# A change to a kernel

A Trainium2 kernel in raw Bass. Each change is traced through the code before it is run; then its result is given, and at the end why.

## The inputs

The reference program's inputs, by name, type and shape:

~~~text
x: float32 [3125, 256]
src: int32 [53125]
dst: int32 [53125]
edge_attr_3: float32 [53125, 3]
L0_gnn_W: float32 [256, 256]
L0_gnn_a_src: float32 [8, 32]
L0_gnn_a_dst: float32 [8, 32]
L0_gnn_edge_W: float32 [256, 3]
L0_gnn_edge_b: float32 [256]
L0_gnn_bias: float32 [256]
L1_gnn_W1l: float32 [256, 256]
L1_gnn_b1l: float32 [256]
L1_gnn_W1r: float32 [256, 256]
L1_gnn_W2l: float32 [256, 256]
L1_gnn_b2l: float32 [256]
L1_gnn_W2r: float32 [256, 256]
L1_gnn_W3l: float32 [256, 256]
L1_gnn_b3l: float32 [256]
L1_gnn_W3r: float32 [256, 256]
L2_gnn_W: float32 [256, 256]
L2_gnn_b: float32 [256]
L3_gnn_W0: float32 [256, 256]
L3_gnn_al0: float32 [4, 64]
L3_gnn_ar0: float32 [4, 64]
L3_gnn_b0: float32 [256]
L3_gnn_W1: float32 [256, 256]
L3_gnn_al1: float32 [4, 64]
L3_gnn_ar1: float32 [4, 64]
L3_gnn_b1: float32 [256]
~~~

## The kernel

This version passes the check below. Parts that the changes do not touch are left out, as marked.

~~~python
import concourse.bass as bass
from concourse import mybir
from contextlib import ExitStack
F32 = mybir.dt.float32
I32 = mybir.dt.int32
BF16 = mybir.dt.bfloat16
F16 = mybir.dt.float16
ALU = mybir.AluOpType
ACT = mybir.ActivationFunctionType
AX = mybir.AxisListType
N, E, D = 3125, 53125, 256
P = 128
FC = D // P
TILES = -(-E // P)
TILES += -TILES % 32
PAD_E = TILES * P
NPAD = -(-N // (5 * P)) * 5 * P
CW = 4 * P
CHUNKS = [(0, P)] + [(lo, CW) for lo in range(P, NPAD, CW)]
NCH = len(CHUNKS)
# ... lines 21 to 25 left out
TW = D + 16
T = 8
NG = TILES // T
SLOTS = T + 1
LAYERS = [("gat_edge", 8, D + 16), ("sum", 0, D), ("sum", 0, D), ("sum", 0, D), ("sum", 0, D),
          ("gat", 4, D + 8), ("gat", 4, D + 8)]
NL = len(LAYERS)
ATT = [l for l in range(NL) if LAYERS[l][0] != "sum"]
# ... lines 34 to 52 left out
TABLES_ASIDE = 16 * 4
ASIDE = 16 * 3 * 4
SUM_BUFS = 4
PENS = 3 * P + 1
TQ = TILES // 4
PARTS = 3
LANDED_BEFORE = {l: 16 * T * NG // SUM_BUFS * ATT.index(l) for l in ATT}
PACK = 4
PACKS = TILES // PACK
SPAN = 36
KEYS = ROWS * SPAN
CP = 14
NCK = -(-PACKS // CP)
CC = CP * SPAN
HQ = 5
NQ = ROWS // HQ
PACKS_OF = [min(CP, PACKS - c * CP) for c in range(NCK)]
PIECE = HQ * CC // 2
# ... lines 71 to 76 stand in the diff
    return isinstance(g, int) and g == NG - 1
def gnn_program(nc, a, out, stop):
    last_stage = NL - 1 if stop is None else stop
    ctx = ExitStack()
    with ctx:
        def sb(name, shape, dt=F32):
            return ctx.enter_context(nc.sbuf_tensor(name, shape, dt))
        def sem(name):
            return ctx.enter_context(nc.semaphore(name))
        xT = sb("xT", [P, FC, NPAD])
        rT = sb("rT", [P, FC, NPAD])
        acc = sb("acc", [P, FC, WIDE])
        den = sb("den", [9, WIDE])
        inv = sb("inv", [9, 2, CW])
        std = sb("std", [P, 2, 8])
        floor = sb("floor", [9, 1])
        norm = sb("norm", [P, NPAD])
        w_table = [sb(f"w_table{s}", [P, FC, TW if s in (0, 5, 6) else D]) for s in range(NL)]
# ... lines 95 to 97 left out
        w_enc = sb("w_enc", [4 * PARTS * PARTS, D], BF16)
# ... lines 99 to 109 left out
        src_idx = sb("src_idx", [P, TILES], I32)
        dst_idx = sb("dst_idx", [P, TILES], I32)
        base = sb("base", [P, NG], I32)
        last = sb("last", [1, NG], I32)
        windows = sb("windows", [1, NG], I32)
        local = sb("local", [P, TILES])
# ... lines 116 to 118 left out
        off = sb("off", [P, TILES])
        in_row = sb("in_row", [P, TILES])
        lo_of = sb("lo_of", [P, TILES], F16)
        iota16 = sb("iota16", [P, KEYS], F16)
        more_upto = sb("more_upto", [P, PACKS])
        more_before = sb("more_before", [P, PACKS])
        more_total = sb("more_total", [P, 1], I32)
        more_at = sb("more_at", [P, 16])
        rows = sb("rows", [P, 4 * T * TW])
        spread = sb("spread", [P, ROWS * P])
        attr_all = spread[:, 0:2 * T * P]
        high_rows = spread[:, 2 * T * P:3 * T * P].bitcast(BF16)
        high_row = high_rows.rearrange("p (h e) -> p h e", h=2)
        near = sb("near", [P, 2, T, 4 * PARTS], BF16)
        split = sb("split", [P, 2, 4, 4 * PARTS], BF16)
        left = sb("left", [P, 2, 4, 4])
        gat_pen_row = sb("gat_pen_row", [1, SEGS * 2 * 4 * SLOTS])
        edge_pen_row = sb("edge_pen_row", [1, 4 * 8 * SLOTS])
        perm = sb("perm", [33, 2, 4, SLOTS])
        edge_perm = sb("edge_perm", [65, 2, 8, SLOTS])
        tile_base = sb("tile_base", [1, TILES], I32)
        edge_turned = attr_all.rearrange("p (b t e) -> p b t e", b=2, t=T)
        low = rT[:, :, :].rearrange("p f n -> p (f n)")
# ... lines 142 to 150 stand in the diff
        w_edge_rest = early[0:4, 4608:4608 + D]
        w_edge_part = early[0:4, 4608 + D:4608 + D + PARTS * D // 2].bitcast(BF16).rearrange("p (k n) -> p k n", k=PARTS)
        turned_hot = attr_all[:, 0:T * P].bitcast(BF16).rearrange("p (b t e) -> p b t e", b=2, t=T)
        gat_hot = [attr_all[:, T * P:2 * T * P].rearrange("p (t n) -> p t n", t=T),
                   w_roots[:, 0:T * P].rearrange("p (t n) -> p t n", t=T)]
        gat_sums = w_roots[:, T * P:T * P + 2 * (D + 4)].rearrange("p (b d) -> p b d", b=2)
        near_all = norm[:, 0:TILES * 2 * PARTS].bitcast(BF16).rearrange("p (t w) -> p t w", t=TILES)
        near_of_tile = rows[0:TQ, 2 * T * TW:2 * T * TW + 2 * P * 4 * PARTS].bitcast(BF16).rearrange("p (j w) -> p j w", j=4)
        xp = [low[:, k * ROWS * P:(k + 1) * ROWS * P].bitcast(BF16).rearrange("p (t d) -> p t d", t=ROWS) for k in range(2)]
        xp.append(spread[:, :].bitcast(BF16).rearrange("p (t d) -> p t d", t=ROWS))
        ring = [rows[:, q * PIECE:(q + 1) * PIECE].bitcast(F16).rearrange("p (h c) -> p h c", h=HQ) for q in range(NQ)]
        adj_stage = [x[:, 0:ROWS * CC // 2].bitcast(F16).rearrange("p (h c) -> p h c", h=ROWS) for x in (low, early)]
        key_hot = [norm[:, k * KEYS // 2:(k + 1) * KEYS // 2].bitcast(F16) for k in range(KEY_BUFS - 1)]
        key_hot.append(spread[:, 2 * T * P:2 * T * P + KEYS // 2].bitcast(F16))
        src_tile = spread[:, 2560:2560 + TILES].bitcast(I32)
        key = spread[:, 2560:2560 + TILES]
        whole = spread[:, 2560 + TILES:2560 + TILES + PACKS].bitcast(I32)
        lo_hot = [spread[:, b * LO_TILES * P // 2:(b + 1) * LO_TILES * P // 2].bitcast(F16).rearrange("p (t n) -> p t n", t=LO_TILES)
# ... lines 169 to 194 left out
        def tb(w, b):
            at = 4 * FC * CW + CW + b * 4 * w
            return rows[:, at:at + 4 * w].rearrange("p (k w) -> p k w", k=4)
        dst_by_group = rT[0:NG, 0, 0:T * P].bitcast(I32)
        in_tile = rT[0:NG, 0, T * P:T * P + T * P // 2].bitcast(BF16)
        first_of_tile = rT[0:NG, 0, 2 * T * P + 16:2 * T * P + 24].bitcast(I32)
# ... lines 201 to 203 left out
        ps = ctx.enter_context(nc.psum_tensor("ps", [P, 8, 512], F32))
        h_ps = ps[:, 0:2, 0:TW]
# ... lines 206 to 218 left out
        gat_ex_ps = [ps[:, 1, b * 4 * T:(b + 1) * 4 * T].rearrange("p (t h) -> p t h", t=T) for b in range(2)]
        gat_max_ps = ps[0:32, 1, 128:256]
        gat_ps = [ps[:, 2 + b, 0:D] for b in range(2)]
        gat_den_ps = [ps[0:4, 2 + b, D:D + P] for b in range(2)]
        edge_den_ps = [ps[0:9, 2 + b, D:D + P] for b in range(2)]
        gat_node_ps = [ps[:, 6 + b, 0:D + 4] for b in range(2)]
        edge_node_ps = [ps[:, 6 + b, 0:TW] for b in range(2)]
        tables = {l: nc.dram_tensor(f"table{l}", (NPAD, LAYERS[l][2]), F32, kind="Internal").ap() for l in ATT}
        scores = {l: nc.dram_tensor(f"scores{l}", (NPAD, 4 * PARTS), BF16, kind="Internal").ap() for l in (5, 6)}
        in_tiles = nc.dram_tensor("in_tiles", (NG, T * P), BF16, kind="Internal").ap()
        attr_parts = nc.dram_tensor("attr_parts", (4 * PARTS * PARTS, PAD_E), BF16, kind="Internal").ap()
        w_edge_parts = nc.dram_tensor("w_edge_parts", (PARTS, 4, D), BF16, kind="Internal").ap()
        pen_ends = nc.dram_tensor("pen_ends", (2, TILES), F32, kind="Internal").ap()
        adjacency = nc.dram_tensor("adjacency", (NCK * NQ * P, HQ * CC), F16, kind="Internal").ap()
        inverse_degrees = nc.dram_tensor("inverse_degrees", (1, NPAD), F32, kind="Internal").ap()
        pen_rows = nc.dram_tensor("pen_rows", (TILES, PENS), F32, kind="Internal").ap()
        loaded = sem("loaded")
# ... lines 236 to 246 stand in the diff
        seg_landed = [sem("seg_landed0"), sem("seg_landed1")]
        gat_seg_landed = [sem(f"gat_seg_landed{j}") for j in range(SEGS)]
        seg_free = sem("seg_free")
        tables_ready = sem("tables_ready")
        aside = sem("aside")
        tables_aside = sem("tables_aside")
        indices_loaded = sem("indices_loaded")
        acc_cleared = sem("acc_cleared")
        attr_split = sem("attr_split")
        turned_hot_ready = sem("turned_hot_ready")
        er_ready = sem("er_ready")
        msg_ready = sem("msg_ready")
        split_step = sem("split_step")
        split_ready = sem("split_ready")
        near_gathered = sem("near_gathered")
        near_turned = sem("near_turned")
        near_held = sem("near_held")
        near_copied = sem("near_copied")
        enc_ready = sem("enc_ready")
        enc_copied = sem("enc_copied")
# ... lines 267 to 315 left out
        key_used = sem("key_used")
# ... lines 317 to 328 left out
        class Steps:
# ... lines 330 to 341 left out
            def wait(self, at):
                self.eng.wait_ge(self.s, at)
# ... lines 344 to 349 left out
        def wait_alone(eng, s, value):
            eng.wait_ge(s, value)
            eng.sem_inc(passed, 1)
        def pair_loop(eng, step):
            for par in range(2):
                step(par, 0, par)
            with eng.Fori(1, NG // 2 - 1) as i:
                for par in range(2):
                    step(2 * i + par, i, par)
            for par in range(2):
                step(NG - 2 + par, NG // 2 - 1, par)
        class Turns:
# ... lines 362 to 364 left out
            def now(self):
                return self.eng.snap(self.reg, min_val=0, max_val=NL * (NG + PACKS + N // P + 1))
# ... lines 367 to 379 left out
        def tables_stored(eng, c):
            if c >= 0 and c // NCH in SUMS:
                eng.wait_ge(parts_ready, c - NCH + 1)
            elif c >= 0:
                eng.wait_ge(stored[c % 2], STORES[c + 1][c % 2])
        def layer_done(eng, l):
            if l in ATT:
                eng.wait_ge(added, NG * (ATT.index(l) + 1) + 1)
                eng.wait_ge(windows_done, NG * (ATT.index(l) + 1))
            else:
                eng.wait_ge(layer_added, l)
        def store_tables(sp, s):
            last = s == last_stage
            for i, (lo, n) in enumerate(CHUNKS):
# ... lines 394 to 396 left out
                to = out if last else tables[s + 1]
# ... lines 398 to 405 left out
        def src_rows(l, par):
            W = LAYERS[l][2]
            at = par * T * TW
            return rows[:, at:at + T * W].rearrange("p (t w) -> p t w", t=T)
# ... lines 410 to 415 left out
        def gat_loop(eng, step, chain=None, per=0):
            def alone(g):
                step(g, g // SUM_BUFS, g % SUM_BUFS)
                if chain:
                    chain.flat()
            for g in range(SUM_BUFS):
                alone(g)
            body = 2 * SUM_BUFS
            with eng.Fori(0, NG // body - 1) as i:
                if chain:
                    chain.enter(i, 2 * per)
                for j in range(body):
                    step(body * i + SUM_BUFS + j, 2 * i + 1 + j // SUM_BUFS, j % SUM_BUFS)
                if chain:
                    chain.leave(NG // body - 1)
            for g in range(NG - body, NG):
                alone(g)
        def tables_landed(eng, l, par, h):
            if l == 0:
                eng.wait_ge(seg_landed[par], SEG_LOADS[l] * (h + 1))
            else:
                eng.wait_ge(gat_seg_landed[par], SEG_LOADS[l] * (NG // SEGS * (l - 5) + h + 1))
        def next_group(j, h, ahead):
            return (j + ahead) % SUM_BUFS, h + (j + ahead) // SUM_BUFS
        def pair_of(j, h):
            return j % 2, 2 * h + j // 2
        def edge_pe(pe, l, turns, sum_turns):
            mm = nc.tensor.matmul
            H = 8
            TH = T * H
            HS = H * SLOTS
            pe.wait_ge(row_out, ROWS * (l + 1))
            pe.wait_ge(tables_aside, TABLES_ASIDE)
            pe.wait_ge(aside, ASIDE + 16)
            def encode(m, j, h, q):
                par, turn = pair_of(j, h)
                if q == 0:
                    pe.wait_ge(attr_landed[par], 16 * (turn + 1))
                if not (q == 0 and isinstance(m, int) and m == 0):
                    pe.wait_ge(enc_copied, 4 * m + q)
                for i in range(2):
                    k = 2 * q + i
# ... lines 458 to 463 stand in the diff
                pe.wait_ge(span_landed[q], 32 * (m + 1))
                if not (q == 0 and isinstance(m, int) and m == 0):
                    pe.wait_ge(prod_ready, 4 * m + q)
                for i in range(2):
                    k = 2 * q + i
                    ins = mm(ps[:, i, 0:TW], edge_turned[:, par, k, :], spans[:, k, :], start=True, stop=True)
                ins.then_inc(h_ready, 1)
            def turn_scores(n):
                if not (isinstance(n, int) and n == 0):
                    pe.wait_ge(resc_copied, n)
                wait_alone(pe, al_ready, n + 1)
                nc.tensor.transpose(alT_ps[0:TH, :], al3[:, 0:TH], ident[:, :]).then_inc(alT_ready, 1)
            def edges(n):
                wait_alone(pe, scans_ready, n + 1)
                for j, ends in ((0, fwd[0:TH + 1, P - 1:P]), (1, bwd[0:TH + 1, 0:1])):
                    ins = mm(edge_ps[:, j * HS:(j + 1) * HS], ends, edge_perm[:, j, :, :].rearrange("p h s -> p (h s)"),
                             start=True, stop=True)
# ... lines 481 to 494 left out
            def sum_tiles(par, b, ks):
                for k in ks:
                    ins = mm(edge_node_ps[par], edge_hot[par][:, k, :], src_rows(l, b)[:, k, 0:TW],
# ... lines 498 to 522 left out
            def step(g, h, j):
                n = None if is_last(g) else g + 1
                m = None if n is None or is_last(n) else n + 1
                of_m = (m, *next_group(j, h, 2))
# ... lines 527 to 569 left out
        def adjacency_pe(pe):
            mm = nc.tensor.matmul
            pe.wait_ge(row_out, ROWS)
            for j in range(PACKS):
                if j >= 4:
                    pe.wait_ge(adj_copied, 2 * (j - 3))
                for k in range(PACK):
# ... lines 577 to 581 left out
                    for h, (at, end) in enumerate(HALVES):
                        ins = mm(adj_ps[j % 4][:, h, 0:(end - at) * SPAN], lo, hot[:, at * SPAN:end * SPAN],
                                 start=k == 0, stop=k == PACK - 1)
                    ins.then_inc(key_used, 1)
            pe.wait_ge(adj_copied, 2 * PACKS)
        def sum_pe(pe, l, turns, sum_turns):
            mm = nc.tensor.matmul
            pe.wait_ge(row_out, ROWS * (l + 1))
            for c in range(NCK):
# ... lines 591 to 593 left out
                for q in range(NQ):
# ... lines 595 to 597 left out
                    for i in range(HQ):
                        t = HQ * q + i
                        for f in range(FC):
                            for k in range(PARTS):
                                ins = mm(chunk_ps[c % 2][:, f, 0:width], xp[k][:, t, f * P:(f + 1) * P], ring[q][:, i, 0:width],
                                         start=t == 0 and k == 0, stop=t == ROWS - 1 and k == PARTS - 1)
                    ins.then_inc(piece_used, 1)
            def window(w):
                pe.wait_ge(more_ready, turns.now() + 1)
                for k in range(PACK):
                    for h, (at, end) in enumerate(HALVES):
                        ins = mm(more_adj_ps[:, h, 0:(end - at) * SPAN], more_lo_hot[:, k, :], more_key_hot[:, k, at * SPAN:end * SPAN],
# ... lines 610 to 613 left out
                for t in range(ROWS):
                    for f in range(FC):
                        for k in range(PARTS):
                            ins = mm(more_ps[:, f, :], xp[k][:, t, f * P:(f + 1) * P], of_tile[:, t, :],
                                     start=t == 0 and k == 0, stop=t == ROWS - 1 and k == PARTS - 1)
# ... lines 619 to 622 left out
        def gat_pe(pe, l, turns, sum_turns):
# ... lines 624 to 626 left out
            ag, gl = NG * ATT.index(l), NG * (l - 5)
            pe.wait_ge(row_out, ROWS * (l + 1))
            def spread_scores(n, j, h):
# ... lines 630 to 632 left out
                for k in range(T):
                    for part in range(PARTS):
                        ins = mm(er_ps[:, k * H:(k + 1) * H], turned_hot[:, par, k, :],
                                 near[:, par, k, part * H:(part + 1) * H], start=part == 0, stop=part == PARTS - 1)
# ... lines 637 to 688 left out
            def step(g, h, j):
# ... lines 690 to 693 left out
                if n is not None:
                    edges(n)
                    if not is_last(n):
                        spread_scores(n + 1, *next_group(j, h, 2))
# ... lines 698 to 707 left out
            for j in range(4):
                if j > 1:
                    pe.wait_ge(near_held, 4 * (l - 5) + j - 1)
                for w in range(4 * PARTS):
                    ins = mm(near_ps[j % 2][:, w // 4, w % 4, :], near_of_tile[:, j, :].rearrange("p (n w) -> p n w", w=4 * PARTS)[:, :, w],
# ... lines 713 to 723 left out
        def node_pe(pe, s):
# ... lines 725 to 740 left out
            def factors(i):
# ... lines 742 to 746 left out
                elif i > 0:
# ... lines 748 to 828 left out
        def edge_act(act, l):
# ... lines 830 to 846 left out
            def encoded(m, q):
                at = 4 * m + q
                act.wait_ge(enc_ready, at + 1)
                if not (isinstance(at, int) and at < 2):
                    act.wait_ge(prod_ready, at - 1)
                nc.scalar.activation(enc[:, q % 2, :, :].rearrange("p t (h d) -> p t h d", h=H)[:, :, :, 1:HEAD],
                                     enc_ps.rearrange("p t (h d) -> p t h d", h=H), ACT.Relu).then_inc(enc_copied, 1)
# ... lines 854 to 863 left out
            def node_sums_out(g, j):
                act.wait_ge(node_ready, g + 1)
                nc.scalar.activation(edge_sums[:, j % 2, 0:D].rearrange("p (h d) -> p h d", h=H),
                                     edge_node_ps[j % 2][:, H:TW].rearrange("p (h d) -> p h d", h=H)[:, :, 1:HEAD], ACT.Copy)
                nc.scalar.activation(edge_sums[:, j % 2, D:D + 9], edge_node_ps[j % 2][:, 0:9], ACT.Copy).then_inc(node_copied, 1)
            def step(g, h, j):
                n = None if is_last(g) else g + 1
                m = None if n is None or is_last(n) else n + 1
                b = (j + 1) % SUM_BUFS
# ... lines 873 to 888 left out
            nc.scalar.activation(enc.rearrange("p b t (h d) -> p (b t h) d", h=H)[:, :, 0:1], unit[:, :].unsqueeze(2).broadcast_to([P, 4 * H, 1]), ACT.Copy)
# ... lines 890 to 898 left out
        def gat_act(act, l):
            H = 4
            TH = T * H
            ag, gl = NG * ATT.index(l), NG * (l - 5)
# ... lines 903 to 921 left out
            def step(g, h, j):
# ... lines 923 to 928 left out
                if not is_last(g):
                    weights(g + 1, (j + 1) % SUM_BUFS)
# ... lines 931 to 940 left out
        def adjacency_act(act):
            act.wait_ge(tables_aside, TABLES_ASIDE)
            for j in range(PACKS):
# ... lines 944 to 948 left out
                act.wait_ge(key_used, PACK * (j + 1))
# ... lines 950 to 953 left out
        def node_act(act, s):
# ... lines 955 to 969 left out
            def middle(i):
# ... lines 971 to 974 left out
                if s == 3:
                    ins = nc.scalar.activation(norm[:, lo:lo + n], norm[:, lo:lo + n], ACT.Sqrt)
# ... lines 977 to 1013 left out
                    middle(x + 1)
                    if x >= 2:
                        rows_out(x - 2, 1)
            else:
                for i in range(NCH):
                    roots_out(i)
                    rows_out(i, 0)
                    middle(i + 1)
                    rows_out(i, 1)
        def edge_dve(dve, l, ch, turns, sum_turns):
            V = nc.vector
            H = 8
            TH = T * H
            HS = H * SLOTS
            node_reg = dve.alloc_register(f"node{l}")
            grid = lambda x: x[:, 0:TH].rearrange("p (t h) -> p t h", h=H)
            def turned_hots(x, j, h):
                par, turn = pair_of(j, h)
# ... lines 1032 to 1042 stand in the diff
                dve.wait_ge(prod_ready, 4 * m + q + 1)
                V.tensor_reduce(grid(al)[:, 2 * q:2 * q + 2, :], prod[:, q % 2, :, :].rearrange("p t (h d) -> p t h d", h=H),
                                AX.X, ALU.add).then_inc(reduced, 1)
            def edge_scores(n, b, h):
                dve.wait_ge(reduced, 4 * n + 4)
                rows_landed(dve, l, b, h)
                ch.then(V.tensor_tensor(grid(al), grid(al), src_rows(l, b)[:, :, 0:H], ALU.add))
                V.scalar_tensor_tensor(al3[:, 0:TH], al[:, 0:TH], 0.2, al[:, 0:TH], ALU.mult, ALU.max).then_inc(al_ready, 1)
            def scans(n, j, h):
                par, turn = pair_of(j, h)
                tables_landed(dve, l, par, turn)
                dve.wait_ge(alT_ready, n + 1)
                aT, pn = alT_ps[0:TH, :], pens[0:TH, par, 0:P + 1]
                V.tensor_tensor_scan(fwd[0:TH, :], pn[:, 0:P], aT, -BIG, ALU.add, ALU.max)
                V.tensor_tensor_scan(bwd[0:TH, ::-1], pn[:, 1:P + 1][:, ::-1], aT[:, ::-1], -BIG, ALU.add,
                                     ALU.max).then_inc(scans_ready, 1)
            def carry(n, par):
                dve.wait_ge(last_ready, n + 1)
# ... lines 1061 to 1080 left out
            def messages(g, b, half):
# ... lines 1082 to 1084 left out
                z = x[:, :, H:TW].rearrange("p t (h d) -> p t h d", h=H)[:, :, :, 1:HEAD]
                V.tensor_tensor(z, z, x[:, :, 0:H].unsqueeze(3).broadcast_to([P, 4, H, D // H]), ALU.mult).then_inc(msg_ready, 1)
            def rescale_node(g, par):
# ... lines 1088 to 1093 left out
                V.tensor_tensor(col, col, resc_f[par][:, :].unsqueeze(2), ALU.mult)
                dcol = den[0:H, bass.ds(node, 1)]
                V.tensor_tensor(dcol, dcol, resc_h[par][0:H, :], ALU.mult).then_inc(rescaled, 1)
# ... lines 1097 to 1101 left out
            def add_group(g, par):
# ... lines 1103 to 1107 left out
                def window(w):
# ... lines 1109 to 1115 left out
                    V.tensor_copy(edge_sums[:, par, 0:D].rearrange("p (h d) -> p h d", h=H),
                                  edge_node_ps[par][:, H:TW].rearrange("p (h d) -> p h d", h=H)[:, :, 1:HEAD])
# ... lines 1118 to 1126 left out
            def step(g, h, j):
                n = None if is_last(g) else g + 1
                m = None if n is None or is_last(n) else n + 1
                of_n, of_x = next_group(j, h, 1), next_group(j, h, 3)
# ... lines 1131 to 1135 left out
                if m is not None:
                    products(m, 0)
                if n is not None:
                    edge_scores(n, *of_n)
                messages(g, j, 1)
                if m is not None:
                    reductions(m, 0)
                if n is not None:
                    scans(n, *of_n)
                if m is not None:
                    products(m, 1)
                if n is not None:
                    carry(n, of_n[0] % 2)
                if m is not None:
                    reductions(m, 1)
                    products(m, 2)
                if n is not None:
                    maxima(n, of_n[0] % 2)
                if m is not None:
# ... lines 1155 to 1161 stand in the diff
            V.memset(bwd[TH:TH + 1, :], 1.0)
            ch.then(V.memset(edge_row, 0.0))
            ch.then(V.memset(edge_row[:, 0, :, 0:1], -BIG))
# ... lines 1165 to 1171 stand in the diff
            products(1, 0)
            edge_scores(0, 0, 0)
            reductions(1, 0)
            scans(0, 0, 0)
            products(1, 1)
            carry(0, 0)
            reductions(1, 1)
# ... lines 1179 to 1185 stand in the diff
            add_group(NG - 1, 1)
        def adjacency_dve(dve):
            V = nc.vector
            def lo_hots(b):
                if b > 1:
                    dve.wait_ge(key_used, LO_TILES * (b - 1))
                V.tensor_tensor(lo_hot[b % 2], iota16[:, 0:P].unsqueeze(1).broadcast_to([P, LO_TILES, P]),
                                lo_of[:, b * LO_TILES:(b + 1) * LO_TILES].unsqueeze(2).broadcast_to([P, LO_TILES, P]),
                                ALU.is_equal).then_inc(lo_made, 1)
            lo_hots(0)
            for t in range(TILES):
                if t % LO_TILES == LO_TILES // 2 and t // LO_TILES + 1 < TILES // LO_TILES:
                    lo_hots(t // LO_TILES + 1)
                if t >= KEY_BUFS:
                    dve.wait_ge(key_used, t - KEY_BUFS + 1)
                V.tensor_scalar(key_hot[t % KEY_BUFS], iota16[:, :], key[:, t:t + 1], None, ALU.is_equal).then_inc(key_made, 1)
        def sum_dve(dve, l, turns, sum_turns, more_turns):
# ... lines 1203 to 1212 left out
            def weigh(j, node):
# ... lines 1214 to 1216 left out
                V.tensor_tensor(weighed[j % 3], sums(j), norm[:, bass.ds(node, SPAN)].unsqueeze(1).broadcast_to([P, FC, SPAN]),
                                ALU.mult).then_inc(window_weighed, 1)
# ... lines 1219 to 1237 left out
            def window(w):
# ... lines 1239 to 1250 left out
                turn, back, keys = more_at[:, 2:3], more_at[:, 3:4], more_at[:, 4:8]
                early_by, late_by = more_at[:, 8:12], more_at[:, 12:16]
                then(V.tensor_tensor(turn, of_w, more_before[:, bass.ds(j, 1)], ALU.subtract))
                then(V.tensor_scalar(back, turn, -float(SPAN), None, ALU.mult))
                then(V.tensor_scalar(keys, off[:, bass.ds(j * PACK, PACK)], back, None, ALU.add))
                V.tensor_scalar(early_by, keys, 0.0, 4.0 * KEYS, ALU.is_lt, ALU.mult)
                then(V.tensor_scalar(late_by, keys, float(SPAN), float(KEYS), ALU.is_ge, ALU.mult))
# ... lines 1258 to 1260 left out
                then(V.scalar_tensor_tensor(at_of, turn, float(SPAN), pack[:, bass.ds(j, 1)], ALU.mult, ALU.add))
# ... lines 1262 to 1265 left out
                at = V.value_load(at_of[0:1, :], min_val=0, max_val=N)
# ... lines 1267 to 1272 left out
                win = acc[:, :, bass.ds(at, SPAN)]
                if mean:
                    then(V.tensor_tensor(weighed[0], more_ps, norm[:, bass.ds(at, SPAN)].unsqueeze(1).broadcast_to([P, FC, SPAN]), ALU.mult))
# ... lines 1276 to 1284 left out
        def gat_dve(dve, l, ch, turns, sum_turns):
# ... lines 1286 to 1289 left out
            ag, gl = NG * ATT.index(l), NG * (l - 5)
# ... lines 1291 to 1296 left out
            def edge_scores(n, b, h):
# ... lines 1298 to 1300 left out
                V.scalar_tensor_tensor(al3[:, 0:TH], al[:, 0:TH], 0.2, al[:, 0:TH], ALU.mult, ALU.max).then_inc(al_ready, 1)
# ... lines 1302 to 1318 left out
            def maxima(n, at):
# ... lines 1320 to 1322 left out
                for j, into in ((0, gat_max_ps), (1, segmax[0:TH, :])):
                    ch.then(V.scalar_tensor_tensor(into, gat_pens[at][0:TH, P + 1 + j * P:2 * P + 1 + j * P],
# ... lines 1325 to 1329 left out
            def messages(g, b, half):
# ... lines 1331 to 1333 left out
                V.tensor_tensor(x[:, :, 0:D].rearrange("p t (h d) -> p t h d", h=H), x[:, :, 0:D].rearrange("p t (h d) -> p t h d", h=H),
                                gat_ex_ps[b % 2][:, 4 * half:4 * half + 4, :].unsqueeze(3).broadcast_to([P, 4, H, D // H]), ALU.mult).then_inc(msg_ready, 1)
            def rescale_node(g, par):
# ... lines 1337 to 1340 left out
                V.tensor_tensor(col, col, gat_resc_ps.unsqueeze(2), ALU.mult)
                dcol = den[0:H, bass.ds(node, 1)]
                V.tensor_tensor(dcol, dcol, resc_h[par][0:H, :], ALU.mult).then_inc(rescaled, 1)
# ... lines 1344 to 1371 left out
            def step(g, h, j):
                n = None if is_last(g) else g + 1
                b, hn = next_group(j, h, 1)
# ... lines 1375 to 1379 left out
                if n is not None:
                    scans(n, b)
                    if not is_last(n):
                        turned_hots(n + 1, *next_group(j, h, 2))
# ... lines 1384 to 1403 left out
            add_group(NG - 1, 1)
        def node_dve(dve, s, ch):
# ... lines 1406 to 1409 left out
            rows_of = slice(0, 9 if s == 0 else LAYERS[s][1])
# ... lines 1411 to 1416 left out
            def reciprocals(i):
# ... lines 1418 to 1420 left out
                x = inv[rows_of, i % 2, 0:n]
                if s == 0 and i > 1:
                    dve.wait_ge(deg_held[i % 2], 16 * (i // 2))
                ch.then(V.tensor_scalar(x, den[rows_of, lo:lo + n], floor[rows_of, :] if s == 0 else 1e-30, None, ALU.max))
                V.reciprocal(x, x).then_inc(inv_ready, 1)
            def inputs(i):
# ... lines 1427 to 1434 left out
                if s in ATT:
                    ch.then(V.tensor_tensor(x, acc[:, :, lo:lo + n], ps[:, 0:FC, 0:n], ALU.mult))
# ... lines 1437 to 1444 left out
                elif s == 3:
                    V.tensor_scalar(norm[:, lo:lo + n], ps[:, 0, 0:n], 1.0, None, ALU.add).then_inc(to_act, 1)
                    V.tensor_tensor(x, acc[:, :, lo:lo + n], xT[:, :, lo:lo + n], ALU.add).then_inc(v_ready, 1)
                else:
                    V.tensor_tensor(x, acc[:, :, lo:lo + n], both(norm[:, lo:lo + n]), ALU.mult).then_inc(to_act, 1)
# ... lines 1450 to 1466 left out
            def diagonals(i):
# ... lines 1468 to 1471 left out
                V.scalar_tensor_tensor(diag[:, 0:n].rearrange("p (k n) -> p k n", k=nk),
                                       ident[:, :].unsqueeze(1).broadcast_to([P, nk, P]), float(D),
                                       std[:, i % 2, 4:4 + nk].unsqueeze(2).broadcast_to([P, nk, P]),
                                       ALU.mult, ALU.mult).then_inc(diag_ready, 1)
            def normed(i):
# ... lines 1477 to 1479 left out
                ins = V.tensor_tensor(x, u[i % 2][:, :, 0:n], both(ps[:, 2, 0:n]), ALU.mult)
                if s == 3 and not last:
# ... lines 1482 to 1484 left out
                    ins = V.tensor_tensor(scaled[i % 2][:, :, 0:n], x, both(norm[:, lo:lo + n]), ALU.mult)
                ins.then_inc(st_ready, 1)
            def inverse_root(i):
                if s == 3:
                    lo, n = CHUNKS[i]
                    dve.wait_ge(from_act, fb + i + 1)
                    ch.then(V.reciprocal(norm[:, lo:lo + n], norm[:, lo:lo + n]))
# ... lines 1492 to 1509 left out
            elif s == 5:
# ... lines 1511 to 1527 left out
        def _(sp):
# ... lines 1529 to 1534 left out
            for n, s in enumerate((0, 5, 6)):
                sp.dma_start(part[n][:, :, 0:D], a[f"w_out{s}"].rearrange("(k p) i -> p k i", p=P)).then_inc(score_loaded[min(n, 1)], 16)
                sp.dma_start(part[n][:, 0, D:D + 4], a[f"score_cols{s}"]).then_inc(score_loaded[min(n, 1)], 16)
                if s == 0:
                    for k in range(FC):
                        sp.dma_start(w_table[0][:, k, 8:TW].rearrange("p (h d) -> p h d", h=8)[:, :, 1:HEAD],
# ... lines 1541 to 1544 left out
            load_index(dst_idx[:, :], a["dst_idx"])
# ... lines 1546 to 1566 left out
            for k in range(PARTS):
                for j in range(PARTS):
                    at = 4 * (PARTS * k + j)
                    sp.dma_start(attr_parts[at:at + 4, :].rearrange("c (b n) -> (c b) n", n=ATTR), attr_part[:, k, :]).then_inc(aside, 16)
# ... lines 1571 to 1573 left out
            sp.dma_start(w_enc[:, :], w_edge_parts.rearrange("k c d -> (k c) d").unsqueeze(0).broadcast_to([PARTS, PARTS * 4, D])
# ... lines 1575 to 1581 left out
            def inverses_out():
# ... lines 1583 to 1587 left out
                sp.dma_start(norm[:, :], inverse_degrees[0:1, :].partition_broadcast(P)).then_inc(norm_loaded, 16)
            def load_adjacency(l):
                for c in range(NCK):
                    for q in range(NQ):
                        at = NQ * c + q
                        if c > 0:
                            sp.wait_ge(piece_used, NQ * NCK * (l - 1) + at - NQ + 1)
                        elif q < 3:
                            sp.wait_ge(row_ready, ROWS * (l + 1))
                        else:
                            sp.wait_ge(parts_ready, NCH * l)
                        made, to = adjacency[at * P:(at + 1) * P, :], ring[q].rearrange("p h c -> p (h c)")
                        if PACKS_OF[c] < CP:
                            made = made.rearrange("p (h c) -> p h c", h=HQ)[:, :, 0:PACKS_OF[c] * SPAN]
                            to = ring[q][:, :, 0:PACKS_OF[c] * SPAN]
                        sp.dma_start(to, made).then_inc(piece_landed[q], 16)
            def high_of(x, par):
                sp.dma_start(high_row[:, par, :], in_tiles[bass.ds(x, 1), :].partition_broadcast(P)).then_inc(high_landed[par], 16)
            def edge_tables(x, h, par):
                early = isinstance(x, int) and x < 2
                if isinstance(x, int) and x == 0:
                    high_of(0, 0)
                    high_of(1, 1)
                elif not is_last(x):
                    sp.wait_ge(edge_turned_ready, x)
                    high_of(x + 1, 1 - par)
                if not early:
                    sp.wait_ge(enc_ready, 4 * x - 4)
# ... lines 1616 to 1624 stand in the diff
                sp.wait_ge(seg_free, x + 1)
                sp.dma_start(pens[0:T * 8, par, :], pen_rows[bass.ds(x * T, T), :].unsqueeze(1).broadcast_to([T, 8, PENS])
                             ).then_inc(seg_landed[par], 16)
                for j in range(2):
                    at = (2 * par + j) * 8 * SLOTS
                    sp.dma_start(edge_pen_row[0:1, at:at + 8 * SLOTS].rearrange("o (h s) -> o h s", h=8)[:, :, 1 - j:SLOTS - j],
                                 pen_ends[j:j + 1, bass.ds(x * T, T)].unsqueeze(1).broadcast_to([1, 8, T])
                                 ).then_inc(seg_landed[par], 16)
            for l in ATT:
                if l >= n_edge_layers:
                    break
                kind, H, _ = LAYERS[l]
                def seg(g, j, l=l, H=H):
                    done = NG * ATT.index(l) + 2
                    sp.wait_ge(seg_free, done if isinstance(g, int) else done - SEGS + g + 1)
                    sp.dma_start(gat_high[j], in_tiles[bass.ds(g, 1), :].partition_broadcast(P)).then_inc(gat_seg_landed[j], 16)
                    sp.dma_start(gat_pens[j][0:T * H, :],
                                 pen_rows[bass.ds(g * T, T), :].unsqueeze(1).broadcast_to([T, H, PENS])).then_inc(gat_seg_landed[j], 16)
                    for k in range(2):
                        at = (2 * j + k) * H * SLOTS
                        sp.dma_start(gat_pen_row[0:1, at:at + H * SLOTS].rearrange("o (h s) -> o h s", h=H)[:, :, 1 - k:SLOTS - k],
# ... lines 1646 to 1655 left out
                else:
# ... lines 1657 to 1661 left out
                    with sp.Fori(1, NG // SEGS) as i:
# ... lines 1663 to 1667 left out
        def _(pool):
# ... lines 1669 to 1676 left out
            def band(x, pattern, base, mult, width, base2=None):
                one_left.then(nc.gpsimd.memset(x, 1.0))
                one_left.then(nc.gpsimd.affine_select(out=x, in_=x, compare_op=ALU.is_ge, fill=0.0,
                                                      base=base, pattern=pattern, channel_multiplier=mult))
                one_left.then(nc.gpsimd.affine_select(out=x, in_=x, compare_op=ALU.is_ge, fill=0.0, base=width - 1 - base,
                                                      pattern=[[-s, n] for s, n in pattern], channel_multiplier=-mult))
# ... lines 1683 to 1691 left out
            for rest, part_of in ((attr_rest, attr_part), (w_edge_rest, w_edge_part)):
                for k in range(PARTS):
                    splitting.then(nc.gpsimd.tensor_copy(part_of[:, k, :], rest))
                    if k < PARTS - 1:
                        splitting.then(nc.gpsimd.tensor_tensor(rest, rest, part_of[:, k, :], ALU.subtract))
            pool.sem_inc(attr_split, 1)
            def split_rows(l):
                for i, (lo, n) in enumerate(CHUNKS):
                    nk, b, at = n // P, (NCH * l + i) % 2, lo // P
                    wait_alone(pool, row_out, ROWS * l + at + nk)
                    x = tb(D, b)[:, 0:nk, :]
                    to = [xp[k][:, at:at + nk, :] for k in range(PARTS)]
# ... lines 1704 to 1713 left out
                    splitting.then(nc.gpsimd.tensor_copy(to[:, :, 0:4], er))
                    splitting.then(nc.gpsimd.tensor_tensor(rest[:, 0, :, :], er, to[:, :, 0:4], ALU.subtract))
                    splitting.then(nc.gpsimd.tensor_copy(to[:, :, 4:8], rest[:, 0, :, :]))
                    splitting.then(nc.gpsimd.tensor_tensor(rest[:, 1, :, :], rest[:, 0, :, :], to[:, :, 4:8], ALU.subtract))
                    nc.gpsimd.tensor_copy(to[:, :, 8:12], rest[:, 1, :, :]).then_inc(split_ready, 1)
            for l in range(n_edge_layers):
                kind = LAYERS[l][0]
                if kind == "sum":
                    split_rows(l)
                    continue
                ag = NG * ATT.index(l)
                if kind == "gat":
                    split_scores(l)
                for c in (NCH * (l + 1) - 2, NCH * (l + 1) - 1):
                    tables_stored(pool, c)
                if kind == "gat":
                    for j in range(4):
# ... lines 1731 to 1736 stand in the diff
                        wait_alone(pool, near_turned, 4 * (l - 4))
                    if l == 0 and g == SUM_BUFS:
                        wait_alone(pool, adj_stored[1], ADJ_STORED)
                        nc.gpsimd.memset(acc[:, :, :], 0.0).then_inc(acc_cleared, 1)
                    if g >= SUM_BUFS:
                        wait_alone(pool, rows_free, ag + g - SUM_BUFS + 1)
                    for k in range(T):
                        if kind == "gat" and g > 0 and k == T // 2:
                            wait_alone(pool, er_ready, NG * (l - 5) + g)
                        pool.indirect_dma_start(
                            src_rows(l, par)[:, k, :], None, tables[l][:, :],
                            bass.IndirectOffsetOnAxis(ap=src_idx[:, g * T + k:g * T + k + 1], axis=0)
# ... lines 1749 to 1754 stand in the diff
            pe.wait_ge(consts, CONSTS)
            def score_weights(n, cols, m):
                for k in range(FC):
                    ins = mm(ps[:, m, 0:cols] if n == 0 else ps[:, 1 + n, m * cols:(m + 1) * cols],
                             part[n][:, k, m * P:(m + 1) * P], st[:, k, n * 16:n * 16 + cols], start=k == 0, stop=k == 1)
                return ins
            pe.wait_ge(score_loaded[0], 64)
            pe.wait_ge(built, 1)
            for m in range(FC):
                ins = score_weights(0, 16, m)
            ins.then_inc(built_pe, 1)
            pe.wait_ge(score_loaded[1], 64)
            pe.wait_ge(built, 2)
            for n in (1, 2):
                for m in range(FC):
                    ins = score_weights(n, 8, m)
            ins.then_inc(built_pe, 1)
# ... lines 1772 to 1781 left out
        def _(act):
# ... lines 1783 to 1786 left out
            for l in range(n_edge_layers):
                if LAYERS[l][0] == "gat_edge":
                    edge_act(act, l)
                elif LAYERS[l][0] == "gat":
# ... lines 1791 to 1793 left out
        def _(dve):
# ... lines 1795 to 1803 left out
            def score_columns(n, H):
                for j in range(2):
                    for k in range(FC):
                        ins = V.tensor_scalar(st[:, k, 16 * n + j * H:16 * n + (j + 1) * H], head_col[H][:, k, :],
                                              part[n][:, 0, D + 2 * j + k:D + 2 * j + k + 1], None, ALU.mult)
# ... lines 1809 to 1815 left out
            for m in range(FC):
                V.tensor_copy(w_table[0][:, m, 0:8], ps[:, m, 0:8])
                ins = V.tensor_copy(w_table[0][:, m, 8:TW].rearrange("p (h d) -> p h d", h=8)[:, :, 0:1], ps[:, m, 8:16].unsqueeze(2))
# ... lines 1819 to 1822 left out
            V.tensor_tensor(by_group(local), by_group(dst_idx), base[:, :].unsqueeze(2).broadcast_to([P, NG, T]), ALU.subtract)
# ... lines 1824 to 1829 left out
            V.scalar_tensor_tensor(lo_of[:, :], src_tile, -float(P), src_idx[:, :], ALU.mult, ALU.add)
            ch.then(V.tensor_tensor(by_pack(off), by_pack(dst_idx), pack[:, :].unsqueeze(2).broadcast_to([P, PACKS, PACK]), ALU.subtract))
            ch.then(V.scalar_tensor_tensor(in_row[:, :], src_tile, float(SPAN), off[:, :], ALU.mult, ALU.add))
            ch.then(V.tensor_scalar(key[:, :], off[:, :], float(SPAN), float(KEYS), ALU.is_ge, ALU.mult))
# ... lines 1834 to 1836 left out
            ch.then(V.tensor_scalar(whole, more_upto[:, :], 1.0 / SPAN, None, ALU.mult))
            ch.then(V.tensor_copy(more_before[:, :], whole))
            ch.then(V.scalar_tensor_tensor(more_upto[:, :], more_before[:, :], -float(SPAN), more_upto[:, :], ALU.mult, ALU.add))
# ... lines 1840 to 1847 left out
            V.tensor_tensor(of_tile(in_tile), of_tile(dst_by_group), first_of_tile.unsqueeze(2).broadcast_to([NG, T, P]), ALU.subtract)
            V.tensor_scalar(tile_at[:, :].unsqueeze(2), seg_of_tile[:, :, 1:2], NPAD - P, 4 * PARTS, ALU.min, ALU.mult)
            V.tensor_scalar(tile_base[:, :], dst_idx[0:1, :], NPAD - P, None, ALU.min)
            for at, x, y in ((0, slice(1, P + 2), slice(0, P + 1)), (P + 1, slice(1, P + 1), slice(0, 1)),
                             (2 * P + 1, slice(1, P + 1), slice(P + 1, P + 2))):
                a, b = seg_of_tile[:, :, x], seg_of_tile[:, :, y]
                ins = V.tensor_tensor(pens_of_tile[:, :, at:at + a.shape[2]], a, b.broadcast_to(list(a.shape)), ALU.not_equal)
# ... lines 1855 to 1862 left out
            V.tensor_scalar(ends_of_tile, ends_of_tile, -BIG, None, ALU.mult)
            ch.then(V.tensor_scalar(pens_of_tile, pens_of_tile, -BIG, None, ALU.mult))
# ... lines 1865 to 1878 left out
            for l in range(n_edge_layers):
# ... lines 1880 to 1882 left out
                elif LAYERS[l][0] == "gat":
# ... lines 1884 to 1889 left out
INS = (["xT", "src_idx", "dst_idx", "base_row", "biases", "w_edge", "attrT"] + [f"w_table{s}" for s in range(NL)]
       + ["w_root1", "w_root2", "w_root3"] + [f"{n}{s}" for s in (0, 5, 6) for n in ("w_out", "score_cols")]
       + ["dst_groups", "dst_seg", "last_row", "pack_row", "last_pack_row"])
def lay_out(x, src, dst, edge_attr_3, **w):
# ... lines 1894 to 1900 left out
    o["src_idx"] = src_p.reshape(TILES, P).T
    o["dst_idx"] = dst_p[1:-1].reshape(TILES, P).T
# ... lines 1903 to 1906 left out
    o["dst_groups"] = dst_p[1:-1].reshape(NG, T * P)
    seg = np.stack([dst_p[t * P:t * P + P + 2] for t in range(TILES)])
    o["dst_seg"] = seg
    attr = np.asarray(edge_attr_3)
    o["attrT"] = np.zeros((4, PAD_E), attr.dtype)
    o["attrT"][:3, :E] = attr.T
# ... lines 1913 to 1943 left out
~~~

## The check

Each version is built for the chip and then run in the instruction-level simulator with its race detector on. The run must end, and the outputs must be finite and agree with the reference within bounds. A version can fail by a data race, a semaphore race, a deadlock, NaN or inf, wrong values, a read of memory that it has not written, or a refusal by the build. The simulator fills memory that was never written with NaN and refuses most reads of bytes that still belong to an earlier tile.

## Change 1, to the kernel above

~~~diff
--- before.py
+++ after.py
@@ -71,6 +71,7 @@
 HALVES = ((0, 13), (13, ROWS))
 KEY_BUFS = 8
 LO_TILES = 16
+SPREAD = 3
 ADJ_STORED = 16 * NCK // 2
 MORE_STEPS = 11
 def is_last(g):
@@ -142,9 +143,10 @@
         edge_hot = [low[:, b * T * P:(b + 1) * T * P].rearrange("p (t n) -> p t n", t=T) for b in range(2)]
         edge_sums = low[:, 2 * T * P:2 * T * P + 2 * (9 + D)].rearrange("p (b d) -> p b d", b=2)
         spans = low[:, 2592:2592 + T * TW].rearrange("p (t w) -> p t w", t=T)
+        target = norm[:, 2080:2080 + 4 * TW].rearrange("p (b t w) -> p b t w", b=2, t=2)
         enc = low[:, 4768:4768 + 4 * 8 * HEAD].rearrange("p (b t d) -> p b t d", b=2, t=2)
         prod = norm[:, 0:4 * 8 * HEAD].rearrange("p (b t d) -> p b t d", b=2, t=2)
-        attr = norm[0:4 * PARTS * PARTS, 1280:1280 + T * P].bitcast(BF16).rearrange("p (b e) -> p b e", b=2)
+        attr = norm[0:4 * PARTS * PARTS, 1056:1056 + T * P].bitcast(BF16).rearrange("p (b e) -> p b e", b=2)
         early = acc[:, :, :].rearrange("p f n -> p (f n)")
         attr_rest = early[:, 0:ATTR]
         attr_part = early[:, ATTR:ATTR + PARTS * ATTR // 2].bitcast(BF16).rearrange("p (k n) -> p k n", k=PARTS)
@@ -236,11 +238,12 @@
         consts = sem("consts")
         built = sem("built")
         src_landed = [sem(f"src_landed{b}") for b in range(SUM_BUFS)]
-        span_landed = [sem(f"span_landed{q}") for q in range(4)]
+        span_landed = [sem(f"span_landed{q}") for q in range(SPREAD)]
         high_landed = [sem("high_landed0"), sem("high_landed1")]
         attr_landed = [sem("attr_landed0"), sem("attr_landed1")]
         edge_turned_ready = sem("edge_turned_ready")
         h_ready = sem("h_ready")
+        target_landed = [sem("target_landed0"), sem("target_landed1")]
         prod_ready = sem("prod_ready")
         reduced = sem("reduced")
         rows_free = sem("rows_free")
@@ -458,6 +461,8 @@
                     ins = mm(enc_ps[:, i, :], attr[:, par, k * P:(k + 1) * P], w_enc[:, :], start=True, stop=True)
                 ins.then_inc(enc_ready, 1)
             def spread(m, j, h, q):
+                if q >= SPREAD:
+                    return
                 par, turn = pair_of(j, h)
                 if q == 0:
                     pe.wait_ge(edge_turned_ready, m + 1)
@@ -1032,11 +1037,16 @@
                 dve.wait_ge(high_landed[par], 16 * (turn + 1))
                 V.tensor_scalar(edge_turned[:, par, :, :].rearrange("p t e -> p (t e)"), high_row[:, par, :], rank[:, 0:1],
                                 None, ALU.is_equal).then_inc(edge_turned_ready, 1)
-            def products(m, q):
-                at = 4 * m + q
-                dve.wait_ge(enc_copied, at + 1)
-                dve.wait_ge(h_ready, at + 1)
-                V.tensor_tensor(prod[:, q % 2, :, :], enc[:, q % 2, :, :], h_ps[:, :, H:TW], ALU.mult).then_inc(prod_ready, 1)
+            def products(m, q, j=None, h=None):
+                dve.wait_ge(enc_copied, 4 * m + q + 1)
+                if q < SPREAD:
+                    dve.wait_ge(h_ready, SPREAD * m + q + 1)
+                    rows_of = h_ps[:, :, H:TW]
+                else:
+                    par, turn = pair_of(j, h)
+                    dve.wait_ge(target_landed[par], 32 * (turn + 1))
+                    rows_of = target[:, par, :, H:TW]
+                V.tensor_tensor(prod[:, q % 2, :, :], enc[:, q % 2, :, :], rows_of, ALU.mult).then_inc(prod_ready, 1)
             def reductions(m, q):
                 if q == 0 and not (isinstance(m, int) and m == 0):
                     dve.wait_ge(al_ready, m)
@@ -1155,7 +1165,7 @@
                     reductions(m, 2)
                 rescale_node(g, j % 2)
                 if m is not None:
-                    products(m, 3)
+                    products(m, 3, *next_group(j, h, 2))
                     reductions(m, 3)
             edge_row = edge_perm[TH:TH + 1, :, :, :]
             V.memset(fwd[TH:TH + 1, :], 1.0)
@@ -1165,7 +1175,7 @@
             ch.then(V.memset(edge_row[:, 1, :, T:SLOTS], -BIG))
             turned_hots(0, 0, 0)
             for q in range(4):
-                products(0, q)
+                products(0, q, 0, 0)
                 reductions(0, q)
             turned_hots(1, 1, 0)
             turned_hots(2, 2, 0)
@@ -1179,7 +1189,7 @@
             products(1, 2)
             maxima(0, 0)
             reductions(1, 2)
-            products(1, 3)
+            products(1, 3, 1, 0)
             reductions(1, 3)
             ch.flat()
             gat_loop(dve, step, ch, EDGE_STEPS)
@@ -1616,9 +1626,9 @@
                 sp.dma_start(attr[:, par, :], attr_parts[:, bass.ds(x * T * P, T * P)]).then_inc(attr_landed[par], 16)
                 if early and x == 0:
                     sp.wait_ge(adj_stored[0], ADJ_STORED)
-                for q in range(4):
+                for q in range(SPREAD):
                     if not (early and x == 0):
-                        sp.wait_ge(h_ready, 4 * x + q - 3)
+                        sp.wait_ge(h_ready, SPREAD * (x - 1) + q + 1)
                     for k in (2 * q, 2 * q + 1):
                         node = sp.value_load(tile_base[0:1, bass.ds(x * T + k, 1)], min_val=0, max_val=NPAD - P)
                         sp.dma_start(spans[:, k, :], tables[0][bass.ds(node, P), :]).then_inc(span_landed[q], 16)
@@ -1731,6 +1741,14 @@
                         pool.indirect_dma_start(
                             near_of_tile[:, j, :], None, scores[l].rearrange("n (w o) -> (n w) o", o=1),
                             bass.IndirectOffsetOnAxis(ap=tile_at[:, j:j + 1], axis=0)).then_inc(near_gathered, 16)
+                def target_rows(g):
+                    if g >= 2:
+                        wait_alone(pool, prod_ready, 4 * (g - 2) + 4)
+                    for k in range(2):
+                        at = g * T + 2 * SPREAD + k
+                        pool.indirect_dma_start(
+                            target[:, g % 2, k, :], None, tables[0][:, :],
+                            bass.IndirectOffsetOnAxis(ap=dst_idx[:, at:at + 1], axis=0)).then_inc(target_landed[g % 2], 16)
                 for g in range(NG):
                     par = g % SUM_BUFS
                     if kind == "gat" and g == 2:
@@ -1749,6 +1767,14 @@
                             ).then_inc(src_landed[par], 16)
                         if rests(kind, g, k):
                             wait_alone(pool, src_landed[par], LANDED_BEFORE[l] + g // SUM_BUFS * 16 * T + 16 * (k + 1))
+                    if l == 0 and g == SUM_BUFS - 1:
+                        wait_alone(pool, key_used, TILES)
+                        for of in range(g):
+                            target_rows(of)
+                    elif l == 0 and g >= SUM_BUFS:
+                        target_rows(g - 1)
+                if l == 0:
+                    target_rows(NG - 1)
         @block.tensor
         def _(pe):
             mm = nc.tensor.matmul
~~~

### Trace

1. The hunks in order.
- `SPREAD = 3` is new.
- `target` is a view of `norm` columns 2080 on, and `attr` moves from `norm` 1280 to 1056.
- `span_landed` shrinks to 3 semaphores, and `target_landed` (two) is new.
- PE `spread` returns for q = 3, so `h_ready` rises by 3 a group.
- DVE `products` takes `j, h`. Its q = 3 form reads `target` in place of `h_ps`.
- Three call sites pass the new arguments.
- SP loads `spans` k = 0..5 and waits on `SPREAD * (x - 1) + q + 1`.
- Pool gains `target_rows`, issued at g = 3 for groups 0..2, then one group behind, and group 51 after the loop.

2. Sizes. E = 53125 gives TILES = 416 and NG = 52. NPAD is 3200 and TW is 272. `h_ps[:, :, H:TW]` is 264 wide and pairs with `enc`, so HEAD = 33. `prod` is 4*8*33 = 1056 columns, 0..1056. `attr` is 1056..2080. `target` is 2080 + 4*272 = 3168, under 3200. The three are disjoint, and no tensor grows.

3. Are the gathered rows the right ones? The old product selected `tables[0][tile_base + in_tile]` through a one-hot, with edge e on output partition e. `dst_idx` is laid out `reshape(TILES, P).T`, so column `g*8+6+k`, partition e, names the same edge's destination. Tiles 6 and 7 of each group match q = 3 (k = 2q, 2q+1). The table row is 272 wide, and so is `target[:, b, k, :]`. `[:, par, :, H:TW]` is [128, 2, 264], equal to `enc[:, 1, :, :]`. Both SBUF inputs start at partition 0, so the quadrant rule does not bite.

4. Padding edges. Tile 415 is k = 7 of group 51, with 5 real edges and 123 padded ones, and it now goes through the gather. A padding index outside 0..3199 would go out of bounds. The padding lines of `lay_out` are left out. Other printed bounds, such as `max_val=N`, suit a padding of about N, which is a stored row. Nothing printed shows a fault.

5. Who held `norm` 2080..3168 before? KEYS = 25*36 = 900, so `key_hot[k]` covers 450 columns each, seven of them up to 3150. Key_hots 4..6 overlap `target`. Pool does `wait_alone(pool, key_used, TILES)`. PE increments `key_used` once per k, 104*4 = 416 in all, after the last read of each hot. DVE's writes precede those reads. That orders the overwrite.

6. The new `attr` place covers parts of key_hots 2, 3 and 4; the old place covered 2 to 5. The new columns 1056..1280 lie in key_hot 2, which was already overlapped. Whatever orders the first `attr` loads on SP is in left-out lines. The set of hots to be free is a subset of the former one, so a guard that covered the old set covers this.

7. Is `dst_idx` loaded when Pool reads it? The keys are computed on DVE from `off`, which comes from `dst_idx`. They lead through `key_made` to PE's `key_used`, and the first target gather follows the wait for 416. The chain carries the load. The table rows are covered by `tables_stored(pool, c)` for the last two chunks.

8. `target` turnover. Group 0 goes to slot 0 and group 1 to slot 1. Group 2 goes to slot 0 after `prod_ready` >= 4, which is `products(0, 3)` complete. Group 3 waits for 8, and group 51 for 4*49+4 = 200. DVE waits for `32 * (turn + 1)` with `pair_of`. Group 4i+j gives parity j % 2 and turn 2h + j//2: m = 1 gives slot 1 and 32; m = 2 gives slot 0 and 64; m = 51 gives slot 1, turn 25 and 832. Each slot has its own semaphore, and the next pair of DMAs is issued only after the earlier pair's wait has been met. The Trainium skill's caution on two in-flight DMAs sharing a semaphore is met: both are needed, for the full 32. No mixed count.

9. Deadlock at the start? Pool stops in `target_rows(2)` until `products(0, 3)`. That product needs target 0, already issued, and spreads and encodes that need SP's spans and attr, not Pool. The `acc` memset at g = 4 now comes after this stop. Does DVE need `acc_cleared` before `products(0, 3)`? The printed prologue runs memsets, `turned_hots(0)`, then products and reductions, with no such wait; the `acc` accesses belong to the node steps. Nothing printed closes a cycle.

10. Middle trip. Pool g = 20 waits for `rows_free` of group 16, raised in step 17, after step 16. Step 16 has `products(18, 3)`, whose target was issued at iteration 19. Then `target_rows(19)` waits for `products(17, 3)`, in step 15: met. Step 17 then finds target 19. Last: iteration 51 waits for `rows_free` of group 47, raised in step 48, after step 47, which needs target 49, issued at iteration 50. Target 50 is issued in iteration 51, and target 51 right after it with its wait for 200 met in step 47. No cycle.

11. `h_ready` counts. PE reaches 3m+3 after group m. DVE waits for 3m+q+1. SP before loading spans of x, piece q, waits for 3(x-1)+q+1: x = 1, q = 0 waits for 1, and x = 51, q = 2 waits for 153, both reached. Spans 6 and 7 are neither loaded nor read. `span_landed[q]` is 32 a group for q < 3.

12. Waits removed with `spread(m, 3)`: PE no longer waits for `prod_ready` 4m+3. `h_ps` reuse is guarded at `spread(m+1, 0)` by `prod_ready` 4(m+1), so banks 0 and 1 are safe. DVE's former wait for the last spread guarded overwriting `edge_turned`. `products(m, 2)` now waits for 3m+3, all of group m's spreads. `turned_hots(2)` comes after `products(0, 2)`, and later hots likewise. A weaker transitive order could matter to the PE step's left-out lines; those cannot be judged.

13. The `enc` side is unchanged: four encodes a group, ACT waiting for `prod_ready` at-1, PE for `enc_copied`. `prod_ready` still rises four times a group.

14. SWDGE load grows by two gathers a group, six around g = 3. The `rests` body is left out. The wait for `prod_ready` spaces the targets, and no printed count shows an overflow.

15. Weighing. The riskiest new access is the Pool gather into `norm` 2080.., closed by the wait for `key_used` 416 first and for `prod_ready` 4(g-2)+4 afterwards. The remaining doubts are the padding indices and PE waits in unprinted lines. The forecast is a pass.

Verdict before the run: it passes the check (chance of passing: 80 in 100).

### Result

The version passed the check. It also gave the right result on a Trainium2 chip.

## Why change 1 passed

A near version failed with a data race:

~~~text
RaceCondition: Single-core race (core 0)
WRITE(norm) without proper synchronization with prior op READ(norm) which is PE instruction #88, but this WRITE is only synchronized with PE instructions through #62. The current op is SDMA packets on SWDGE queue 0 (qPoolDynamic) engines 0,1,2,3,4,5,6,7,8,9,10,11,12,13,14,15 (#16 on engine 0).
Prior Instruction I-6810 :  PE Matmult out=[dt.float32@ps_set+3584:[[4096, 128], [1, 432]]] in=[dt.float16@norm_set+4068:[[6400, 128], [1, 432]], dt.float16@spread_set+1536:[[6400, 128], [1, 128]]] start_tensor_calc=True stop_tensor_calc=False tile_size=(128, 128) tile_position=(0, 0)  update:S[key_used]++1
[cut]
~~~

From that version to this one:

~~~diff
--- before.py
+++ after.py
@@ -1768,5 +1768,9 @@
                         if rests(kind, g, k):
                             wait_alone(pool, src_landed[par], LANDED_BEFORE[l] + g // SUM_BUFS * 16 * T + 16 * (k + 1))
-                    if l == 0 and g > 0:
+                    if l == 0 and g == SUM_BUFS - 1:
+                        wait_alone(pool, key_used, TILES)
+                        for of in range(g):
+                            target_rows(of)
+                    elif l == 0 and g >= SUM_BUFS:
                         target_rows(g - 1)
                 if l == 0:
~~~

The riskiest access is the first Pool gather into `target`, because `norm` still serves the adjacency work as `key_hot`. KEYS is 900, so each float16 hot takes 450 columns of `norm`. `key_hot[4]` is 1800 to 2250, and slot 0 of `target` is 2080 to 2624.

The near version ran `target_rows(g - 1)` from `g > 0`. `target_rows(0)` has no wait of its own (`if g >= 2`). Its message names a PE read at float16 offset 4068, which is 3600 + 13*36: the second half of `key_hot[4]`, columns 2034 to 2250. The read meets slot 0 in 2080 to 2250. The WRITE on qPoolDynamic was ordered only through PE #62, and the read was #88. The writer is likely `target_rows(0)`: slot 1 starts at 2624, and group 2 waits for `prod_ready`.

In this version `wait_alone(pool, key_used, TILES)` stands before the first target gather. PE adds one per tile on its last half matmul, 104*4 = 416 = TILES, so all reads of the hots are done. Later reuse of a slot is held by `prod_ready` at `4 * (g - 2) + 4`. The rule, that a Pool DMA write must wait for the last PE reader of aliased bytes, follows from the code and the message.

The trace in hindsight. Step 5 decided it: it found key_hots 4 to 6 under `target` and closed them with the wait for 416, the very line the near version lacks. Step 8 closed the later reuse. Recounted: 3168 columns, 832 for m = 51, 200 for group 51, 153 for SP's last wait. Steps 4, 6, 9, 12 and 14 leaned in part on left-out lines (padding indices, the first `attr` guard, `acc_cleared`, PE's step, `rests`). The pass settles for the simulator that none of them fails the check; the chip run separately gave the right result.

To carry over. When a change gathers by DMA into a view of a buffer that an earlier phase used under another name, work out both column ranges and find the wait, before the first write to each slot, that counts the last read of the old view.
